# A change to a kernel

A Trainium2 kernel in raw Bass. Each change is traced through the code before it is run; then its result is given, and at the end why.

## The inputs

From the reference program:

~~~python
kernel_name = 'mk_gnn_resnorm_d2_gnn_r32_443ba5'
~~~

The reference program's inputs, by name, type and shape:

~~~text
x: float32 [3125, 128]
src: int32 [50000]
dst: int32 [50000]
edge_type_4: int32 [50000]
edge_weight: float32 [50000]
L0_gnn_W1: float32 [4, 128, 128]
L0_gnn_root1: float32 [128, 128]
L0_gnn_b1: float32 [128]
L0_gnn_W2: float32 [4, 128, 128]
L0_gnn_root2: float32 [128, 128]
L0_gnn_b2: float32 [128]
L1_gnn_W: float32 [256, 128]
L1_gnn_b: float32 [128]
~~~

## The kernel

This version passes the check below. Parts that the changes do not touch are left out, as marked.

~~~python
import numpy as np
import concourse.bass as bass
from concourse import mybir
from contextlib import ExitStack
N_NODES, FEAT, N_EDGES, RELS = 3125, 128, 50000, 4
P = 128
BLOCKS = -(-N_NODES // P)
NP = BLOCKS * P
TILES = -(-N_EDGES // P)
LAST_EDGES = N_EDGES - (TILES - 1) * P
U = 17
ITERS = TILES // U
HALVES = [(0, 9), (9, U)]
assert ITERS * U == TILES
EARLY_PASSES = 2
EARLY = U * EARLY_PASSES
BATCH = 2
EARLY_BATCHES = EARLY // BATCH
AHEAD = 5
EARLY_LOOPS = (EARLY_BATCHES - AHEAD) // 2
EARLY_END = EARLY_PASSES + EARLY_LOOPS
FIRST_PASS = [EARLY_PASSES, 0, 0]
BEFORE = [0, ITERS - EARLY_PASSES, 2 * ITERS - EARLY_PASSES]
assert EARLY == BATCH * (AHEAD + 2 * EARLY_LOOPS)
BANK = 512
WIN = 64
STRIDE = BANK - WIN
BANKS = -(-N_NODES // STRIDE)
DEG = BANKS * BANK
ALLN = BANKS * STRIDE
READY = [j * STRIDE // P for j in range(BANKS)] + [BLOCKS]
FINAL = [9, 13, 16, 18, 20, 22, ITERS]
SECOND = [0, 0, 4, 9, 13, 17, 21, BLOCKS]
SPREAD = [(3, range(0, 4)), (6, range(4, BANKS))]
BEGUN = [[], [], [1], [2], [3], [], [4, 5, 6, 0]]
assert len(FINAL) == len(BEGUN) == BANKS and max(b - a for a, b in zip(READY, READY[1:])) <= 4
assert all(s <= r for s, r in zip(SECOND, READY))
STAGES = 4
EARLY_BANKS = 3
assert EARLY_BANKS + BATCH + 1 < BANKS and EARLY_END < FINAL[0]
X_PARTS = [(0, 4 * P), (4 * P, 12 * P), (12 * P, NP)]
EPS = 1e-5
def build(nc, x, x_rows, srcs, dsts, types, weights, w1, root1, b1, w2, root2, b2, w3, b3, out):
    fp32, bf16, i32 = mybir.dt.float32, mybir.dt.bfloat16, mybir.dt.int32
    ALU, ACT, AX = mybir.AluOpType, mybir.ActivationFunctionType, mybir.AxisListType
    tables = [nc.dram_tensor(f"table{n}", (NP, RELS * FEAT if n < 2 else FEAT), fp32, kind="Internal").ap()
              for n in range(3)]
    rows = [t.rearrange("n (r f) -> (n r) f", f=FEAT) for t in tables[:2]] + [tables[2]]
    with ExitStack() as ctx:
        def sb(name, shape, dt=fp32):
            return ctx.enter_context(nc.sbuf_tensor(name, shape, dt))
        def sem(name):
            return ctx.enter_context(nc.semaphore(name))
# ... lines 54 to 60 left out
        wtop = sb("wtop", [P, FEAT])
        wbot = sb("wbot", [P, FEAT])
# ... lines 63 to 65 left out
        ident = sb("ident", [P, P])
# ... lines 67 to 71 left out
        dst_f = sb("dst_f", [P, TILES])
        base_f = sb("base_f", [P, TILES])
        rel_f = sb("rel_f", [P, TILES])
        bank_f = sb("bank_f", [P, TILES])
        idx12 = sb("idx12", [P, TILES], i32)
        w12 = sb("w12", [P, TILES])
        real = sb("real", [P, 1])
        col_i = sb("col_i", [1, TILES], i32)
        deg_col_i = sb("deg_col_i", [1, TILES], i32)
        col_t = sb("col_t", [1, TILES])
        ext = sb("ext", [P, 4])
        outside = sb("outside", [P, BANKS + 1])
        is_type = sb("is_type", [P, RELS, EARLY])
        ext_all = sb("ext_all", [P, 4])
        scale2 = sb("scale2", [P, 2])
        ok_f = sb("ok_f", [1, 2])
        ok_i = sb("ok_i", [1, 1], i32)
        idx_slot = sb("idx_slot", [P, U], i32)
        msg = sb("msg", [P, U, FEAT])
        sel = sb("sel", [P, U, WIN])
        hit_sel = sb("hit_sel", [P, U, WIN], bf16)
# ... lines 93 to 102 left out
        x_t = sb("x_t", [P, NP])
        h_t = sb("h_t", [P, NP])
        z_t = sb("z_t", [P, NP])
        node_rows = sb("node_rows", [P, 2 * BLOCKS, FEAT])
        x2_nm = node_rows[:, 0:BLOCKS, :]
        u_nm = node_rows[:, BLOCKS:2 * BLOCKS, :]
        early = node_rows[:, 0:EARLY, :]
        x2_t = sb("x2_t", [P, NP])
        deg_sb = sb("deg_sb", [8, BANK])
        deg_x = sb("deg_x", [P, BANKS, STRIDE])
# ... lines 113 to 116 left out
        rstd = sb("rstd", [P, BLOCKS])
        nmr = sb("nmr", [P, BLOCKS])
        ps = ctx.enter_context(nc.psum_tensor("ps", [P, 8 * BANK], fp32))
        acc = ps[:, 0:BANKS * BANK].rearrange("p (j c) -> p j c", c=BANK)
        def tail_of(t):
            return t[:, 0:ALLN].rearrange("p (j c) -> p j c", c=STRIDE)[:, 1:BANKS, 0:WIN]
# ... lines 123 to 128 left out
        s_early_ahead, s_early_rest = sem("s_early_ahead"), sem("s_early_rest")
# ... lines 130 to 134 left out
        s_tab_mm, s_tab_sb = sem("s_tab_mm"), sem("s_tab_sb")
# ... lines 136 to 143 left out
        s_z, s_zn, s_stat, s_std, s_rstd, s_x2 = (
            sem("s_z"), sem("s_zn"), sem("s_stat"), sem("s_std"), sem("s_rstd"), sem("s_x2"))
        s_x2t_mm, s_x2t, s_dx, s_sp, s_u = sem("s_x2t_mm"), sem("s_x2t"), sem("s_dx"), sem("s_sp"), sem("s_u")
        s_ov, s_sig, s_sn, s_stat2, s_std2, s_rstd2, s_y, s_out = (
            sem("s_ov"), sem("s_sig"), sem("s_sn"), sem("s_stat2"), sem("s_std2"), sem("s_rstd2"),
            sem("s_y"), sem("s_out"))
        block = ctx.enter_context(nc.Block())
        def stops(layer):
            found = [(p, "final", j) for j, p in enumerate(FINAL)]
            return sorted(found + [(p, "spread", banks) for p, banks in SPREAD] * (layer == 1), key=lambda s: s[0])
        FIRST_PIECE = [0, BLOCKS, 2 * BLOCKS, 2 * BLOCKS + BANKS]
        def table_done(layer, slot):
            return 16 * len([n for n in range(FIRST_PIECE[layer + 1]) if n % STAGES == slot])
        @block.sync
        def _(sp):
            sp.dma_start(wall[0][:, :, :], w1.rearrange("r i o -> i r o")).then_inc(s_ld_w1, 16)
            for n, (lo, hi) in enumerate(X_PARTS):
                sp.dma_start(x_t[:, lo:hi], x[:, lo:hi]).then_inc(s_ld_x[n], 16)
                if n == 0:
                    sp.dma_start(dst_i[:, :], dsts).then_inc(s_ld_dst, 16)
            sp.dma_start(root[0][:, :], root1).then_inc(s_ld_w, 16)
            sp.dma_start(bias[0][:, :], b1.rearrange("(f a) -> f a", a=1)).then_inc(s_ld_w, 16)
            sp.dma_start(wall[1][:, :, :], w2.rearrange("r i o -> i r o")).then_inc(s_ld_w, 16)
            sp.dma_start(root[1][:, :], root2).then_inc(s_ld_w, 16)
            sp.dma_start(bias[1][:, :], b2.rearrange("(f a) -> f a", a=1)).then_inc(s_ld_w, 16)
            sp.dma_start(wtop[:, :], w3[0:FEAT, :]).then_inc(s_ld_w, 16)
            sp.dma_start(wbot[:, :], w3[FEAT:2 * FEAT, :]).then_inc(s_ld_w, 16)
            sp.dma_start(b3_all[:, :], b3.rearrange("(a f) -> a f", a=1).to_broadcast([P, FEAT])).then_inc(s_ld_w, 16)
            for layer in range(3):
                for n in range(FIRST_PIECE[layer], FIRST_PIECE[layer + 1]):
                    sp.wait_ge(s_tab_sb, n + 1)
                    b = n - FIRST_PIECE[layer]
                    if layer < 2:
                        dest, piece = tables[layer][b * P:(b + 1) * P, :], stage[:, n % STAGES, :]
                    else:
                        dest = tables[2][READY[b] * P:READY[b + 1] * P, :].rearrange("(q p) f -> p q f", p=P)
                        piece = stage[:, n % STAGES, 0:(READY[b + 1] - READY[b]) * FEAT].rearrange("p (q f) -> p q f", f=FEAT)
                    sp.dma_start(dest, piece).then_inc(s_tab_out[n % STAGES], 16)
            count = 0
            for j in range(BANKS):
                sp.wait_ge(s_y, READY[j + 1])
                lo, hi = READY[j], min(READY[j + 1], N_NODES // P)
                sp.dma_start(out[lo * P:hi * P, :].rearrange("(b p) f -> p b f", p=P),
                             x2_nm[:, lo:hi, :]).then_inc(s_out, 16)
                count += 1
            sp.dma_start(out[(BLOCKS - 1) * P:N_NODES, :],
                         x2_nm[0:N_NODES - (BLOCKS - 1) * P, BLOCKS - 1, :]).then_inc(s_out, 16)
            count += 1
            sp.wait_ge(s_out, 16 * count)
        @block.gpsimd
        def _(pool):
            nc.gpsimd.memset(ident[:, :], 0.0).then_inc(s_clear, 1)
            nc.gpsimd.memset(row_sel[:, :, :], 0.0).then_inc(s_clear, 1)
            nc.gpsimd.iota(iota[:, 0:WIN], [[1, WIN]], base=0, channel_multiplier=0,
                           allow_small_or_imprecise_dtypes=True).then_inc(s_const, 1)
            nc.gpsimd.iota(part[:, :], [[0, 1]], base=0, channel_multiplier=1,
                           allow_small_or_imprecise_dtypes=True).then_inc(s_const, 1)
            pool.wait_ge(s_clear, 2)
            nc.gpsimd.affine_select(out=ident[:, :], in_=ident[:, :], compare_op=ALU.not_equal, fill=1.0,
                                    base=0, pattern=[[-1, P]], channel_multiplier=1).then_inc(s_const, 1)
            nc.gpsimd.affine_select(out=row_sel[:, :, :], in_=row_sel[:, :, :], compare_op=ALU.not_equal,
                                    fill=1.0, base=0, pattern=[[-1, BANKS], [0, P]],
                                    channel_multiplier=1).then_inc(s_const, 1)
            def early_rows(lo, hi, done):
                for t in range(lo, hi):
                    pool.indirect_dma_start(early[:, t, :], None, x_rows,
                                            bass.IndirectOffsetOnAxis(src_i[:, t:t + 1], 0)).then_inc(done, 16)
            pool.wait_ge(s_ld_src, 16)
            early_rows(0, AHEAD * BATCH, s_early_ahead)
            pool.wait_ge(s_ext, 4)
            nc.gpsimd.partition_all_reduce(ext_all[:, :], ext[:, :], P, bass.bass_isa.ReduceOp.max)\
                .then_inc(s_ext_all, 1)
            early_rows(AHEAD * BATCH, EARLY, s_early_rest)
            for layer in range(3):
                for n in range(STAGES):
                    pool.wait_ge(s_tab_out[n], table_done(layer, n))
                with pool.Fori(0, ITERS - FIRST_PASS[layer]) as i:
                    for half, (lo, hi) in enumerate(HALVES):
                        pool.wait_ge(s_idx, 2 * i + (2 * BEFORE[layer] + half + 1))
                        pool.sem_inc(s_gate, 1)
                        for k in range(lo, hi):
                            pool.indirect_dma_start(
                                msg[:, k, :], None, rows[layer],
                                bass.IndirectOffsetOnAxis(idx_slot[:, k:k + 1], 0)).then_inc(s_msg[k], 16)
        @block.scalar
        def _(act):
# ... lines 230 to 232 left out
            def table_piece(n):
                bank = n % 2
                act.wait_ge(s_tab_mm, n + 1)
                if n >= STAGES:
                    act.wait_ge(s_tab_out[n % STAGES], 16 * (n // STAGES))
                nc.scalar.copy(stage[:, n % STAGES, :], ps[:, bank * BANK:(bank + 1) * BANK])\
                    .then_inc(s_tab_sb, 1)
            def half_indices(layer, i, lo, hi):
                table = idx12 if layer < 2 else src_i
                act.wait_ge(s_used, U * i + (U * BEFORE[layer] + hi))
                nc.scalar.copy(idx_slot[:, lo:hi], table[:, bass.ds(U * i + (U * FIRST_PASS[layer] + lo), hi - lo)])\
                    .then_inc(s_idx, 1)
            def indices(layer, start, end):
                with act.Fori(start - FIRST_PASS[layer], end - FIRST_PASS[layer]) as i:
                    for lo, hi in HALVES:
                        half_indices(layer, i, lo, hi)
            def early_batch(batch, slot):
                nc.scalar.copy(early_now[:, :, :], early[:, bass.ds(batch * BATCH, BATCH), :]).then_inc(s_early_now, 1)
                act.wait_ge(s_early_tr, batch + 1)
                nc.scalar.copy(early_t[:, slot, :], acc[:, BANKS - 1, 0:BATCH * P]).then_inc(s_early_t, 1)
            for n in range(BLOCKS):
                table_piece(n)
            def softplus():
                act.wait_ge(s_x2, BLOCKS)
                nc.scalar.activation(u_nm[:, :, :], x2_nm[:, :, :], ACT.Exp).then_inc(s_sp, 1)
                act.wait_ge(s_sp, 1)
                nc.scalar.activation(u_nm[:, :, :], u_nm[:, :, :], ACT.Ln, bias=1.0).then_inc(s_sp, 1)
            def norm(j, stat, std, ready, source, done):
                lo, hi = READY[j], READY[j + 1]
                act.wait_ge(stat, j + 1)
                nc.scalar.activation(rstd[:, lo:hi], mv[:, lo:hi, 1], ACT.Sqrt, bias=eps[:, 0:1]).then_inc(std, 1)
                act.wait_ge(ready, j + 1)
                for b in range(lo, hi):
                    nc.scalar.activation(x2_nm[:, b, :], source(b), ACT.Identity,
                                         bias=nmr[:, b:b + 1], scale=rstd[:, b:b + 1]).then_inc(done, 1)
            def final(layer, j):
                lo = 0 if j == 0 else WIN
                if layer == 0:
                    act.wait_ge(s_bank_read, j + 1)
                    nc.scalar.activation(h_t[:, j * STRIDE + lo:(j + 1) * STRIDE], acc[:, j, lo:STRIDE],
                                         ACT.Relu, bias=bias[0][:, 0:1]).then_inc(s_h_act, 1)
                    for b in range(SECOND[j], SECOND[j + 1]):
                        table_piece(BLOCKS + b)
                elif layer == 1:
                    norm(j, s_stat, s_std, s_rstd,
                         lambda b: ps[:, DEG + (b - READY[j]) * P:DEG + (b - READY[j] + 1) * P], s_x2)
                else:
                    act.wait_ge(s_ov, j + 1)
                    if j > 0:
                        nc.scalar.activation(z_t[:, j * STRIDE:j * STRIDE + WIN], shared2[:, j - 1, :],
                                             ACT.Sigmoid).then_inc(s_sig, 1)
                    nc.scalar.activation(z_t[:, j * STRIDE + lo:(j + 1) * STRIDE], acc[:, j, lo:STRIDE],
                                         ACT.Sigmoid).then_inc(s_sig, 1)
                    norm(j, s_stat2, s_std2, s_rstd2, lambda b: u_nm[:, b, :], s_y)
            def spread(banks):
                for d in banks:
                    act.wait_ge(s_deg_mm, d + 1)
                    nc.scalar.copy(deg_x[:, d, :], ps[:, DEG:DEG + STRIDE]).then_inc(s_deg_b, 1)
            act.wait_ge(s_edges, 3)
            sorted_flag = act.value_load(ok_i[0:1, 0:1], min_val=0, max_val=1)
            for layer in range(3):
                if layer == 0:
                    indices(0, EARLY_PASSES, EARLY_PASSES + 1)
                with act.If(sorted_flag == 1):
                    at = 0
                    if layer == 0:
                        act.wait_ge(s_early_ahead, 16 * AHEAD * BATCH)
                        for b in range(AHEAD):
                            early_batch(b, b % 2)
                        act.wait_ge(s_early_rest, 16 * (EARLY - AHEAD * BATCH))
                        with act.Fori(0, EARLY_LOOPS) as i:
                            for half, (lo, hi) in enumerate(HALVES):
# ... lines 305 to 317 left out
                with act.Else():
                    if layer == 0:
                        act.wait_ge(s_early_ahead, 16 * AHEAD * BATCH)
                        act.wait_ge(s_early_rest, 16 * (EARLY - AHEAD * BATCH))
                        for b in range(EARLY_BATCHES):
                            early_batch(b, b % 2)
# ... lines 324 to 330 left out
        def _(dve):
            chain = [0]
            def link(ins):
                chain[0] += 1
                ins.then_inc(s_order, 1)
                dve.wait_ge(s_order, chain[0])
            V = nc.vector
# ... lines 338 to 342 left out
            V.memset(h_t[:, ALLN:NP], 0.0).then_inc(s_const, 1)
            V.memset(z_t[:, ALLN:NP], 0.0).then_inc(s_const, 1)
            dve.wait_ge(s_ld_dst, 16)
            V.tensor_copy(dst_f[:, :], dst_i[:, :]).then_inc(s_dstf, 1)
            dve.wait_ge(s_ld_src, 16)
            dve.wait_ge(s_ld_e, 32)
            link(V.scalar_tensor_tensor(idx12[:, :], src_i[:, :], float(RELS), typ_i[:, :], ALU.mult, ALU.add))
            V.reduce_max(ext[:, 0:1], ew[:, :], axis=AX.X).then_inc(s_ext, 1)
            V.tensor_reduce(ext[:, 1:2], ew[:, :], AX.X, ALU.min, negate=True).then_inc(s_ext, 1)
            dve.wait_ge(s_base_mm, 1)
            link(V.tensor_copy(base_f[:, :], ps[:, DEG:DEG + TILES]))
            link(V.tensor_tensor(rel_f[:, :], dst_f[:, :], base_f[:, :], ALU.subtract))
            V.reduce_max(ext[:, 2:3], rel_f[:, :], axis=AX.X).then_inc(s_ext, 1)
            link(V.tensor_reduce(outside[:, BANKS - 1:BANKS], rel_f[:, :], AX.X, ALU.min, negate=True))
            for j in range(BANKS - 1):
                link(V.tensor_reduce(outside[:, j:j + 1], dst_f[:, U * FINAL[j]:TILES], AX.X, ALU.min, negate=True))
                link(V.tensor_scalar_add(outside[:, j:j + 1], outside[:, j:j + 1], float(STRIDE * (j + 1))))
            link(V.reduce_max(outside[:, BANKS:BANKS + 1], dst_f[:, 0:U * EARLY_END], axis=AX.X))
            link(V.tensor_scalar_add(outside[:, BANKS:BANKS + 1], outside[:, BANKS:BANKS + 1],
                                     float(1 - STRIDE * EARLY_BANKS)))
            V.reduce_max(ext[:, 3:4], outside[:, :], axis=AX.X).then_inc(s_ext, 1)
            for r in range(RELS):
                V.tensor_single_scalar(is_type[:, r, :], typ_i[:, 0:EARLY], float(r), ALU.is_equal)\
                    .then_inc(s_order, 1)
                chain[0] += 1
            link(V.tensor_single_scalar(bank_f[:, :], base_f[:, :], float(STRIDE), ALU.is_ge))
            for j in range(2, BANKS):
                link(V.scalar_tensor_tensor(bank_f[:, :], base_f[:, :], float(STRIDE * j), bank_f[:, :],
                                            ALU.is_ge, ALU.add))
            V.scalar_tensor_tensor(col_i[:, :], bank_f[0:1, :], float(WIN), base_f[0:1, :], ALU.mult, ALU.add)\
                .then_inc(s_edges, 1)
            link(V.scalar_tensor_tensor(col_t[:, :], bank_f[0:1, :], -float(STRIDE), base_f[0:1, :],
                                        ALU.mult, ALU.add))
            V.tensor_scalar_add(deg_col_i[:, :], col_t[:, :], float(DEG)).then_inc(s_edges, 1)
            dve.wait_ge(s_const, 10)
            link(V.tensor_single_scalar(real[:, :], part[:, :], float(LAST_EDGES), ALU.is_lt))
# ... lines 379 to 392 left out
            sorted_flag = dve.value_load(ok_i[0:1, 0:1], min_val=0, max_val=1)
            def select(layer, t, n, sel_to, hit_to, bank_to, hit, hits, done):
                tiles, wide = bass.ds(t, n), [P, n, WIN]
                columns = iota[:, 0:WIN].unsqueeze(1).to_broadcast(wide)
                rel = rel_f[:, tiles].unsqueeze(2).to_broadcast(wide)
                if layer == 2:
                    V.tensor_tensor(sel_to, columns, rel, ALU.is_equal).then_inc(done, 1)
                    return
                V.tensor_tensor(hit_to, columns, rel, ALU.is_equal).then_inc(hit, 1)
# ... lines 402 to 406 left out
                V.tensor_tensor(sel_to, hit_to, w12[:, tiles].unsqueeze(2).to_broadcast(wide), ALU.mult)\
                    .then_inc(done, 1)
            def half_near(layer, i, half):
                lo, hi = HALVES[half]
                dve.wait_ge(s_used, U * i + (U * BEFORE[layer] + hi))
                hits = 4 * i + 2 * (half + 1) if layer == 0 else 2 * i + (4 * BEFORE[1] + half + 1)
                select(layer, U * i + (U * FIRST_PASS[layer] + lo), hi - lo, sel[:, lo:hi, :], hit_sel[:, lo:hi, :],
                       deg_bank[:, lo:hi, :], s_hit, hits, s_sel)
            def near(layer, start, end):
                with dve.Fori(start - FIRST_PASS[layer], end - FIRST_PASS[layer]) as i:
                    for half in range(2):
                        half_near(layer, i, half)
            def early_place(batch, m):
                return early[:, bass.ds(batch * BATCH + m, 1), :].rearrange("p a f -> p (a f)")
            def early_messages(batch, place):
                for m in range(BATCH):
                    dve.wait_ge(s_early_mm, BATCH * batch + (m + 1))
                    for r in range(RELS):
# ... lines 425 to 428 left out
                        else:
                            dve.wait_ge(s_early_part, (RELS - 1) * BATCH * batch + ((RELS - 1) * m + r))
                            last = V.scalar_tensor_tensor(place(batch, m), product, holds, place(batch, m),
                                                          ALU.mult, ALU.add)
                        last.then_inc(s_early_msg if r == RELS - 1 else s_early_part, 1)
            def early_near(batch, slot):
                dve.wait_ge(s_early_used, BATCH * batch + (U - BATCH))
                select(0, batch * BATCH, BATCH, early_sel[:, slot, :, :], early_hit_sel[:, slot, :, :],
                       early_deg_bank[:, slot, :, :], s_early_hit, 2 * batch + 2, s_early_sel)
                early_messages(batch, lambda batch, m: early_msg[:, slot, m, :])
            def wide(layer, early_tiles=False):
                first = 0 if early_tiles else U * FIRST_PASS[layer]
                before = 0 if early_tiles else U * BEFORE[layer]
                used = s_early_used if early_tiles else s_used
                with dve.Fori(0, EARLY_PASSES if early_tiles else ITERS - FIRST_PASS[layer]) as i:
                    for k in range(U):
                        done = k if k == 0 else k - 1
                        dve.wait_ge(used, U * i + (before + U + done))
                        if early_tiles:
                            V.tensor_copy(early_msg[:, 0, k % 2, :].unsqueeze(1), early[:, bass.ds(U * i + k, 1), :])\
                                .then_inc(s_early_sel, 1)
                        dst = dst_f[:, bass.ds(U * i + (first + k), 1)]
                        if layer == 2:
                            V.tensor_scalar(wide_sel[:, k % 2, :], iota[:, :], dst, None, ALU.is_equal)\
                                .then_inc(s_sel, 1)
                        else:
                            V.tensor_scalar(wide_sel[:, k % 2, :], iota[:, :], dst,
                                            w12[:, bass.ds(U * i + (first + k), 1)], ALU.is_equal, ALU.mult)\
                                .then_inc(s_early_sel if early_tiles else s_sel, 1)
                        if layer == 0:
                            V.tensor_scalar(wide_deg[:, k % 2, :], iota[:, :], dst, None, ALU.is_equal)\
                                .then_inc(s_early_hit if early_tiles else s_hit, 1)
            def statistics(j, source, done):
                lo, hi = READY[j], READY[j + 1]
                for b in range(lo, hi):
                    last = V.bn_stats(stats[:, b, :], source(b))
                    if b < hi - 1:
                        last.then_inc(s_order, 1)
                        chain[0] += 1
                link(last)
                for b in range(lo, hi):
                    last = V.bn_aggr(mv[:, b, :], stats[:, b, :])
                    if b < hi - 1:
                        last.then_inc(s_order, 1)
                        chain[0] += 1
                last.then_inc(done, 1)
            def inverse(j, std, done):
                lo, hi = READY[j], READY[j + 1]
                dve.wait_ge(std, j + 1)
                link(V.reciprocal(rstd[:, lo:hi], rstd[:, lo:hi]))
                V.scalar_tensor_tensor(nmr[:, lo:hi], mv[:, lo:hi, 0], -1.0, rstd[:, lo:hi],
                                       ALU.mult, ALU.mult).then_inc(done, 1)
            def final(layer, j):
                dve.wait_ge(s_sum, BANKS * layer + j + 1)
                nodes = slice(j * STRIDE, (j + 1) * STRIDE)
                first = slice(j * STRIDE, j * STRIDE + WIN)
                common = acc[:, j, STRIDE:BANK]
                if layer == 0:
                    if j < BANKS - 1:
                        last = V.tensor_scalar(shared[:, j, :], common, bias[0][:, 0:1], None, ALU.add)
                        if j == 0:
# ... lines 490 to 498 left out
                elif layer == 1:
                    if j < BANKS - 1:
                        link(V.tensor_copy(shared[:, j, :], common))
                    last = V.scalar_tensor_tensor(z_t[:, nodes], acc[:, j, 0:STRIDE], bias[1][:, 0:1],
                                                  x_t[:, nodes], ALU.add, ALU.add)
                    if j > 0:
                        link(last)
                        last = V.tensor_tensor(z_t[:, first], z_t[:, first], shared[:, j - 1, :], ALU.add)
                    last.then_inc(s_z, 1)
                    dve.wait_ge(s_zn, j + 1)
                    statistics(j, lambda b: ps[:, DEG + (b - READY[j]) * P:DEG + (b - READY[j] + 1) * P], s_stat)
                    inverse(j, s_std, s_rstd)
                    dve.wait_ge(s_x2t_mm, j + 1)
                    V.tensor_copy(x2_t[:, READY[j] * P:READY[j + 1] * P], ps[:, 0:(READY[j + 1] - READY[j]) * P])\
                        .then_inc(s_x2t, 1)
                    n, k = 2 * BLOCKS + j, READY[j + 1] - READY[j]
                    dve.wait_ge(s_tab_mm, n + 1)
                    dve.wait_ge(s_tab_out[n % STAGES], 16 * (n // STAGES))
                    V.tensor_tensor(stage[:, n % STAGES, 0:k * FEAT].rearrange("p (q f) -> p q f", f=FEAT),
                                    ps[:, DEG:DEG + k * FEAT].rearrange("p (q f) -> p q f", f=FEAT),
                                    b3_all[:, :].unsqueeze(1).to_broadcast([P, k, FEAT]), ALU.add)\
                        .then_inc(s_tab_sb, 1)
                    for d in BEGUN[j]:
                        dve.wait_ge(s_deg_b, d + 1)
                        dve.wait_ge(s_x2t, j + 1)
                        V.tensor_tensor(deg_x[:, d, :], deg_x[:, d, :], x2_t[:, d * STRIDE:(d + 1) * STRIDE],
                                        ALU.mult).then_inc(s_dx, 1)
                else:
                    if j == 0:
# ... lines 528 to 535 left out
                    if j > 0:
                        V.tensor_tensor(shared2[:, j - 1, :], acc[:, j, 0:WIN], shared[:, j - 1, :], ALU.add)\
                            .then_inc(s_ov, 1)
                    dve.wait_ge(s_sn, j + 1)
                    lo, hi = READY[j], READY[j + 1]
                    link(V.tensor_tensor(u_nm[:, lo:hi, :],
                                         ps[:, DEG:DEG + (hi - lo) * P].rearrange("p (b f) -> p b f", f=P),
                                         u_nm[:, lo:hi, :], ALU.add))
                    statistics(j, lambda b: u_nm[:, b, :], s_stat2)
                    inverse(j, s_std2, s_rstd2)
            wide_iotas = 0
            for layer in range(3):
                chain_before = chain[0]
                with dve.If(sorted_flag == 1):
                    at = 0
                    if layer == 0:
                        for b in range(AHEAD - 1):
                            early_near(b, b % 2)
                        half_near(0, 0, 0)
# ... lines 555 to 568 left out
                with dve.Else():
                    chain[0] = chain_before
                    if layer == 0:
# ... lines 572 to 581 left out
                        wide(0, early_tiles=True)
                        dve.wait_ge(s_early_used, U + EARLY)
                    wide(layer)
                    for j in range(BANKS):
                        final(layer, j)
                if layer == 0:
                    dve.wait_ge(s_deg_sum, 1)
                    V.tensor_copy(deg_sb[:, :], ps[0:8, DEG:DEG + BANK]).then_inc(s_deg, 1)
                elif layer == 1:
                    dve.wait_ge(s_x2, BLOCKS)
        @block.tensor
        def _(pe):
            T = nc.tensor
            def table_product(n, source, weight):
                b = n % BLOCKS
                if n >= 2:
                    pe.wait_ge(s_tab_sb, n - 1)
                T.matmul(ps[:, (n % 2) * BANK:(n % 2 + 1) * BANK], source[:, b * P:(b + 1) * P],
                         weight[:, :, :].rearrange("p r f -> p (r f)"), start=True, stop=True).then_inc(s_tab_mm, 1)
            def clear(j, rows=P):
                T.matmul(ps[0:rows, j * BANK:(j + 1) * BANK], zeros[:, 0:rows], zeros[:, :], start=True, stop=False,
                         skip_group_check=True)
            def close(j, rows=P):
                return T.matmul(ps[0:rows, j * BANK:(j + 1) * BANK], zeros[:, 0:rows], zeros[:, :], start=False,
                                stop=True, skip_group_check=True)
            def transposes(source, lo, hi, column):
                for b in range(lo, hi):
                    last = T.transpose(ps[:, column + (b - lo) * P:column + (b - lo + 1) * P], source(b), ident[:, :])
                return last
            def bases():
                pe.wait_ge(s_const, 10)
                pe.wait_ge(s_dstf, 1)
                T.matmul(ps[:, DEG:DEG + TILES], ones_row[:, :], dst_f[0:1, :], start=True, stop=True)\
                    .then_inc(s_base_mm, 1)
# ... lines 616 to 628 left out
            def registers(values, least, most):
                return nc.values_load_multi_w_load_instructions(
                    values, engines=[mybir.EngineType.PE], min_val=least, max_val=most,
                    skip_runtime_bounds_check_because="worked out from destinations, which are nodes")[1]
            def root_term(layer, source, j):
                clear(j)
                T.matmul(acc[:, j, 0:STRIDE], root[layer][:, :], source[:, j * STRIDE:(j + 1) * STRIDE],
                         start=False, stop=False, skip_group_check=True)
            def half_near(layer, i, half):
                lo, hi = HALVES[half]
                first = U * i + (U * FIRST_PASS[layer] + lo)
                cols = registers(col_i[0:1, bass.ds(first, hi - lo)], 0, BANKS * BANK - WIN)
                if layer == 0:
                    deg_cols = registers(deg_col_i[0:1, bass.ds(first, hi - lo)], DEG, 8 * BANK - WIN)
                pe.wait_ge(s_sel, 2 * i + (2 * BEFORE[layer] + half + 1))
                for k in range(lo, hi):
                    pe.wait_ge(s_msg[k], 16 * i + 16 * (BEFORE[layer] + 1))
                    last = T.matmul(ps[:, bass.ds(cols[k - lo], WIN)], msg[:, k, :], sel[:, k, :],
                                    start=False, stop=False, skip_group_check=True)
                    if layer == 0:
                        last = T.matmul(ps[0:8, bass.ds(deg_cols[k - lo], WIN)], deg_bank[:, k, :],
                                        hit_sel[:, k, :], start=False, stop=False, skip_group_check=True)
                    last.then_inc(s_used, 1)
            def near(layer, start, end):
                with pe.Fori(start - FIRST_PASS[layer], end - FIRST_PASS[layer]) as i:
                    for half in range(2):
                        half_near(layer, i, half)
            def early_transposes(batch):
                pe.wait_ge(s_early_now, batch + 1)
                if isinstance(batch, int) and batch == 0:
                    pass
                else:
                    pe.wait_ge(s_early_t, batch)
                for m in range(BATCH):
                    last = T.transpose(acc[:, BANKS - 1, m * P:(m + 1) * P], early_now[:, m, :], ident[:, :])
                last.then_inc(s_early_tr, 1)
            def early_products(batch, slot, first=False):
                pe.wait_ge(s_early_t, batch + 1)
                for m in range(BATCH):
                    if not first:
                        pe.wait_ge(s_early_msg, BATCH * batch + (m + 1 - BATCH))
                    T.matmul(acc[:, EARLY_BANKS + m, :], early_t[:, slot, m * P:(m + 1) * P],
                             wall[0][:, :, :].rearrange("p r f -> p (r f)"), start=True, stop=True)\
                        .then_inc(s_early_mm, 1)
            def early_sums(batch, slot):
                cols = registers(col_i[0:1, bass.ds(batch * BATCH, BATCH)], 0, BANKS * BANK - WIN)
                deg_cols = registers(deg_col_i[0:1, bass.ds(batch * BATCH, BATCH)], DEG, 8 * BANK - WIN)
                pe.wait_ge(s_early_sel, batch + 1)
                pe.wait_ge(s_early_msg, BATCH * batch + BATCH)
                for m in range(BATCH):
                    T.matmul(ps[0:8, bass.ds(deg_cols[m], WIN)], early_deg_bank[:, slot, m, :],
                             early_hit_sel[:, slot, m, :], start=False, stop=False, skip_group_check=True)
                    T.matmul(ps[:, bass.ds(cols[m], WIN)], early_msg[:, slot, m, :], early_sel[:, slot, m, :],
                             start=False, stop=False, skip_group_check=True).then_inc(s_early_used, 1)
            def wide(layer, early_tiles=False):
                with pe.Fori(0, EARLY_PASSES if early_tiles else ITERS - FIRST_PASS[layer]) as i:
                    for k in range(U):
                        if early_tiles:
                            message = early_msg[:, 0, k % 2, :]
                            pe.wait_ge(s_early_sel, 2 * U * i + 2 * (k + 1))
                            pe.wait_ge(s_early_hit, U * i + (k + 1))
                        else:
                            message = msg[:, k, :]
                            pe.wait_ge(s_msg[k], 16 * i + 16 * (BEFORE[layer] + 1))
                            pe.wait_ge(s_sel, U * i + (U * BEFORE[layer] + k + 1))
                            if layer == 0:
                                pe.wait_ge(s_hit, U * i + (k + 1))
                        for j in range(BANKS):
                            c = slice(j * STRIDE, (j + 1) * STRIDE)
                            last = T.matmul(acc[:, j, 0:STRIDE], message, wide_sel[:, k % 2, c],
                                            start=False, stop=False, skip_group_check=True)
                            if layer == 0:
                                last = T.matmul(ps[0:8, DEG:DEG + STRIDE], bank_col[:, j, :], wide_deg[:, k % 2, c],
                                                start=False, stop=False, skip_group_check=True)
                        last.then_inc(s_early_used if early_tiles else s_used, 1)
            def spread(banks):
                pe.wait_ge(s_deg, 1)
                for d in banks:
                    if d > 0:
                        pe.wait_ge(s_deg_b, d)
                    last = T.matmul(ps[:, DEG:DEG + STRIDE], row_sel[:, d, :], deg_sb[:, 0:STRIDE],
                                    start=True, stop=(d == 0), skip_group_check=True)
                    if d > 0:
                        last = T.matmul(ps[:, DEG:DEG + WIN], row_sel[:, d - 1, :], deg_sb[:, STRIDE:BANK],
                                        start=False, stop=True, skip_group_check=True)
                    last.then_inc(s_deg_mm, 1)
            def final(layer, j):
                close(j).then_inc(s_sum, 1)
                lo, hi = READY[j], READY[j + 1]
                if layer == 0:
                    if j == BANKS - 1:
                        close(BANKS, 8).then_inc(s_deg_sum, 1)
                    if j > 0:
                        pe.wait_ge(s_h_act, j + 1)
                        pe.wait_ge(s_h_dve, j)
                        for b in range(SECOND[j], SECOND[j + 1]):
                            table_product(BLOCKS + b, h_t, wall[1])
                    if j > 1:
                        root_term(1, h_t, j)
                elif layer == 1:
                    pe.wait_ge(s_z, j + 1)
                    pe.wait_ge(s_deg_b, BANKS)
                    pe.wait_ge(s_tab_sb, 2 * BLOCKS + j)
                    transposes(lambda b: z_t[:, b * P:(b + 1) * P], lo, hi, DEG).then_inc(s_zn, 1)
                    pe.wait_ge(s_x2, hi)
                    transposes(lambda b: x2_nm[:, b, :], lo, hi, 0).then_inc(s_x2t_mm, 1)
                    pe.wait_ge(s_x2t, j + 1)
                    for b in range(lo, hi):
                        last = T.matmul(ps[:, DEG + (b - lo) * P:DEG + (b - lo + 1) * P],
                                        x2_t[:, b * P:(b + 1) * P], wtop[:, :], start=True, stop=True)
                    last.then_inc(s_tab_mm, 1)
                    for n, d in enumerate(BEGUN[j]):
                        pe.wait_ge(s_dx, sum(map(len, BEGUN[:j])) + n + 1)
                        clear(d)
                        T.matmul(acc[:, d, 0:STRIDE], wbot[:, :], deg_x[:, d, :],
                                 start=False, stop=False, skip_group_check=True)
                else:
                    pe.wait_ge(s_sig, 2 * j + 1)
                    if j > 0:
                        pe.wait_ge(s_stat2, j)
                    transposes(lambda b: z_t[:, b * P:(b + 1) * P], lo, hi, DEG).then_inc(s_sn, 1)
            def sums(layer):
                with pe.If(sorted_flag == 1):
                    at = 0
                    if layer == 0:
                        clear(BANKS, 8)
                        for j in range(EARLY_BANKS):
                            root_term(0, x_t, j)
                        for b in range(AHEAD):
                            early_transposes(b)
                            if b > 0:
                                early_products(b - 1, (b - 1) % 2, first=(b == 1))
                            if b > 1:
                                early_sums(b - 2, b % 2)
                        with pe.Fori(0, EARLY_LOOPS) as i:
                            for half in range(2):
                                half_near(0, i, half)
                                slot = (AHEAD + half) % 2
                                early_transposes(2 * i + (AHEAD + half))
                                early_products(2 * i + (AHEAD + half - 1), 1 - slot)
                                early_sums(2 * i + (AHEAD + half - 2), slot)
                        b = EARLY_BATCHES
                        early_products(b - 1, (b - 1) % 2)
                        early_sums(b - 2, b % 2)
                        early_sums(b - 1, (b - 1) % 2)
                        for j in range(EARLY_BANKS, BANKS):
                            root_term(0, x_t, j)
                        at = EARLY_END
                    for passes, what, arg in stops(layer):
                        near(layer, at, passes)
                        at = passes
                        final(layer, arg) if what == "final" else spread(arg)
                with pe.Else():
                    if layer == 0:
                        for b in range(EARLY_BATCHES):
                            early_transposes(b)
                            early_products(b, b % 2, first=(b == 0))
                        pe.wait_ge(s_early_msg, EARLY)
                        clear(BANKS, 8)
                        for j in range(BANKS):
                            root_term(0, x_t, j)
                        wide(0, early_tiles=True)
                    wide(layer)
                    for _, what, arg in stops(layer):
                        final(layer, arg) if what == "final" else spread(arg)
            pe.wait_ge(s_tab_sb, FIRST_PIECE[1])
            sums(0)
            pe.wait_ge(s_tab_sb, FIRST_PIECE[2])
            for j in range(2):
                root_term(1, h_t, j)
            sums(1)
            sums(2)
def edges_by_tile(a):
    return np.ascontiguousarray(np.pad(np.asarray(a), (0, TILES * P - N_EDGES), mode="edge").reshape(TILES, P).T)
def kernel(x, src, dst, edge_type_4, edge_weight, L0_gnn_W1, L0_gnn_root1, L0_gnn_b1, L0_gnn_W2, L0_gnn_root2,
# ... lines 804 to 816 left out
    for name, a in laid.items():
        a = np.ascontiguousarray(a)
        arrays[f"in_{name}"] = a
        args.append(nc.dram_tensor(f"in_{name}", a.shape, mybir.dt.from_np(a.dtype), kind="ExternalInput").ap())
    args.append(nc.dram_tensor("out_y", (N_NODES, FEAT), mybir.dt.float32, kind="ExternalOutput").ap())
# ... lines 822 to 825 left out
~~~

## The check

Each version is built for the chip and then run in the instruction-level simulator with its race detector on. The run must end, and the outputs must be finite and agree with the reference within bounds. A version can fail by a data race, a semaphore race, a deadlock, NaN or inf, wrong values, a read of memory that it has not written, or a refusal by the build. The simulator fills memory that was never written with NaN and refuses most reads of bytes that still belong to an earlier tile.

## Change 1, to the kernel above

~~~diff
--- before.py
+++ after.py
@@ -37,6 +37,7 @@
 assert all(s <= r for s, r in zip(SECOND, READY))
 STAGES = 4
 EARLY_BANKS = 3
+BEGIN = [(EARLY_END, EARLY_BANKS), (EARLY_END + 1, EARLY_BANKS + 2)]
 assert EARLY_BANKS + BATCH + 1 < BANKS and EARLY_END < FINAL[0]
 X_PARTS = [(0, 4 * P), (4 * P, 12 * P), (12 * P, NP)]
 EPS = 1e-5
@@ -80,7 +81,7 @@
         deg_col_i = sb("deg_col_i", [1, TILES], i32)
         col_t = sb("col_t", [1, TILES])
         ext = sb("ext", [P, 4])
-        outside = sb("outside", [P, BANKS + 1])
+        outside = sb("outside", [P, BANKS + len(BEGIN)])
         is_type = sb("is_type", [P, RELS, EARLY])
         ext_all = sb("ext_all", [P, 4])
         scale2 = sb("scale2", [P, 2])
@@ -154,6 +155,12 @@
         FIRST_PIECE = [0, BLOCKS, 2 * BLOCKS, 2 * BLOCKS + BANKS]
         def table_done(layer, slot):
             return 16 * len([n for n in range(FIRST_PIECE[layer + 1]) if n % STAGES == slot])
+        def shared_norm(lo, hi):
+            return lo + (hi - lo + 1) // 2
+        def z_block(j, b):
+            lo, mid = READY[j], shared_norm(READY[j], READY[j + 1])
+            column = DEG + (b - lo) * P if b < mid else (b - mid) * P
+            return ps[:, column:column + P]
         @block.sync
         def _(sp):
             sp.dma_start(wall[0][:, :, :], w1.rearrange("r i o -> i r o")).then_inc(s_ld_w1, 16)
@@ -210,10 +217,11 @@
                                             bass.IndirectOffsetOnAxis(src_i[:, t:t + 1], 0)).then_inc(done, 16)
             pool.wait_ge(s_ld_src, 16)
             early_rows(0, AHEAD * BATCH, s_early_ahead)
+            early_rows(AHEAD * BATCH, U, s_early_rest)
             pool.wait_ge(s_ext, 4)
             nc.gpsimd.partition_all_reduce(ext_all[:, :], ext[:, :], P, bass.bass_isa.ReduceOp.max)\
                 .then_inc(s_ext_all, 1)
-            early_rows(AHEAD * BATCH, EARLY, s_early_rest)
+            early_rows(U, EARLY, s_early_rest)
             for layer in range(3):
                 for n in range(STAGES):
                     pool.wait_ge(s_tab_out[n], table_done(layer, n))
@@ -262,7 +270,7 @@
                 act.wait_ge(stat, j + 1)
                 nc.scalar.activation(rstd[:, lo:hi], mv[:, lo:hi, 1], ACT.Sqrt, bias=eps[:, 0:1]).then_inc(std, 1)
                 act.wait_ge(ready, j + 1)
-                for b in range(lo, hi):
+                for b in range(lo, shared_norm(lo, hi)):
                     nc.scalar.activation(x2_nm[:, b, :], source(b), ACT.Identity,
                                          bias=nmr[:, b:b + 1], scale=rstd[:, b:b + 1]).then_inc(done, 1)
             def final(layer, j):
@@ -275,7 +283,7 @@
                         table_piece(BLOCKS + b)
                 elif layer == 1:
                     norm(j, s_stat, s_std, s_rstd,
-                         lambda b: ps[:, DEG + (b - READY[j]) * P:DEG + (b - READY[j] + 1) * P], s_x2)
+                         lambda b: z_block(j, b), s_x2)
                 else:
                     act.wait_ge(s_ov, j + 1)
                     if j > 0:
@@ -357,9 +365,10 @@
             for j in range(BANKS - 1):
                 link(V.tensor_reduce(outside[:, j:j + 1], dst_f[:, U * FINAL[j]:TILES], AX.X, ALU.min, negate=True))
                 link(V.tensor_scalar_add(outside[:, j:j + 1], outside[:, j:j + 1], float(STRIDE * (j + 1))))
-            link(V.reduce_max(outside[:, BANKS:BANKS + 1], dst_f[:, 0:U * EARLY_END], axis=AX.X))
-            link(V.tensor_scalar_add(outside[:, BANKS:BANKS + 1], outside[:, BANKS:BANKS + 1],
-                                     float(1 - STRIDE * EARLY_BANKS)))
+            for n, (passes, banks) in enumerate(BEGIN):
+                above = outside[:, BANKS + n:BANKS + n + 1]
+                link(V.reduce_max(above, dst_f[:, 0:U * passes], axis=AX.X))
+                link(V.tensor_scalar_add(above, above, float(1 - STRIDE * banks)))
             V.reduce_max(ext[:, 3:4], outside[:, :], axis=AX.X).then_inc(s_ext, 1)
             for r in range(RELS):
                 V.tensor_single_scalar(is_type[:, r, :], typ_i[:, 0:EARLY], float(r), ALU.is_equal)\
@@ -472,12 +481,16 @@
                         last.then_inc(s_order, 1)
                         chain[0] += 1
                 last.then_inc(done, 1)
-            def inverse(j, std, done):
+            def norm(j, std, ready, source, done):
                 lo, hi = READY[j], READY[j + 1]
                 dve.wait_ge(std, j + 1)
                 link(V.reciprocal(rstd[:, lo:hi], rstd[:, lo:hi]))
                 V.scalar_tensor_tensor(nmr[:, lo:hi], mv[:, lo:hi, 0], -1.0, rstd[:, lo:hi],
-                                       ALU.mult, ALU.mult).then_inc(done, 1)
+                                       ALU.mult, ALU.mult).then_inc(ready, 1)
+                dve.wait_ge(ready, j + 1)
+                for b in range(shared_norm(lo, hi), hi):
+                    V.tensor_scalar(x2_nm[:, b, :], source(b), rstd[:, b:b + 1], nmr[:, b:b + 1], ALU.mult, ALU.add)\
+                        .then_inc(done, 1)
             def final(layer, j):
                 dve.wait_ge(s_sum, BANKS * layer + j + 1)
                 nodes = slice(j * STRIDE, (j + 1) * STRIDE)
@@ -506,8 +519,8 @@
                         last = V.tensor_tensor(z_t[:, first], z_t[:, first], shared[:, j - 1, :], ALU.add)
                     last.then_inc(s_z, 1)
                     dve.wait_ge(s_zn, j + 1)
-                    statistics(j, lambda b: ps[:, DEG + (b - READY[j]) * P:DEG + (b - READY[j] + 1) * P], s_stat)
-                    inverse(j, s_std, s_rstd)
+                    statistics(j, lambda b: z_block(j, b), s_stat)
+                    norm(j, s_std, s_rstd, lambda b: z_block(j, b), s_x2)
                     dve.wait_ge(s_x2t_mm, j + 1)
                     V.tensor_copy(x2_t[:, READY[j] * P:READY[j + 1] * P], ps[:, 0:(READY[j + 1] - READY[j]) * P])\
                         .then_inc(s_x2t, 1)
@@ -542,7 +555,7 @@
                                          ps[:, DEG:DEG + (hi - lo) * P].rearrange("p (b f) -> p b f", f=P),
                                          u_nm[:, lo:hi, :], ALU.add))
                     statistics(j, lambda b: u_nm[:, b, :], s_stat2)
-                    inverse(j, s_std2, s_rstd2)
+                    norm(j, s_std2, s_rstd2, lambda b: u_nm[:, b, :], s_y)
             wide_iotas = 0
             for layer in range(3):
                 chain_before = chain[0]
@@ -712,6 +725,23 @@
                         last = T.matmul(ps[:, DEG:DEG + WIN], row_sel[:, d - 1, :], deg_sb[:, STRIDE:BANK],
                                         start=False, stop=True, skip_group_check=True)
                     last.then_inc(s_deg_mm, 1)
+            def second_steps(j):
+                lo, hi = READY[j], READY[j + 1]
+                def transpose_x2():
+                    pe.wait_ge(s_x2, hi)
+                    transposes(lambda b: x2_nm[:, b, :], lo, hi, 0).then_inc(s_x2t_mm, 1)
+                def third_table():
+                    pe.wait_ge(s_x2t, j + 1)
+                    for b in range(lo, hi):
+                        last = T.matmul(ps[:, DEG + (b - lo) * P:DEG + (b - lo + 1) * P],
+                                        x2_t[:, b * P:(b + 1) * P], wtop[:, :], start=True, stop=True)
+                    last.then_inc(s_tab_mm, 1)
+                    for n, d in enumerate(BEGUN[j]):
+                        pe.wait_ge(s_dx, sum(map(len, BEGUN[:j])) + n + 1)
+                        clear(d)
+                        T.matmul(acc[:, d, 0:STRIDE], wbot[:, :], deg_x[:, d, :],
+                                 start=False, stop=False, skip_group_check=True)
+                return transpose_x2, third_table
             def final(layer, j):
                 close(j).then_inc(s_sum, 1)
                 lo, hi = READY[j], READY[j + 1]
@@ -729,19 +759,9 @@
                     pe.wait_ge(s_z, j + 1)
                     pe.wait_ge(s_deg_b, BANKS)
                     pe.wait_ge(s_tab_sb, 2 * BLOCKS + j)
-                    transposes(lambda b: z_t[:, b * P:(b + 1) * P], lo, hi, DEG).then_inc(s_zn, 1)
-                    pe.wait_ge(s_x2, hi)
-                    transposes(lambda b: x2_nm[:, b, :], lo, hi, 0).then_inc(s_x2t_mm, 1)
-                    pe.wait_ge(s_x2t, j + 1)
                     for b in range(lo, hi):
-                        last = T.matmul(ps[:, DEG + (b - lo) * P:DEG + (b - lo + 1) * P],
-                                        x2_t[:, b * P:(b + 1) * P], wtop[:, :], start=True, stop=True)
-                    last.then_inc(s_tab_mm, 1)
-                    for n, d in enumerate(BEGUN[j]):
-                        pe.wait_ge(s_dx, sum(map(len, BEGUN[:j])) + n + 1)
-                        clear(d)
-                        T.matmul(acc[:, d, 0:STRIDE], wbot[:, :], deg_x[:, d, :],
-                                 start=False, stop=False, skip_group_check=True)
+                        last = T.transpose(z_block(j, b), z_t[:, b * P:(b + 1) * P], ident[:, :])
+                    last.then_inc(s_zn, 1)
                 else:
                     pe.wait_ge(s_sig, 2 * j + 1)
                     if j > 0:
@@ -771,13 +791,25 @@
                         early_products(b - 1, (b - 1) % 2)
                         early_sums(b - 2, b % 2)
                         early_sums(b - 1, (b - 1) % 2)
-                        for j in range(EARLY_BANKS, BANKS):
+                        for j in range(BEGIN[0][1], BEGIN[1][1]):
                             root_term(0, x_t, j)
-                        at = EARLY_END
+                        half_near(0, EARLY_LOOPS, 0)
+                        root_term(0, x_t, BEGIN[1][1])
+                        half_near(0, EARLY_LOOPS, 1)
+                        for j in range(BEGIN[1][1] + 1, BANKS):
+                            root_term(0, x_t, j)
+                        at = EARLY_END + 1
                     for passes, what, arg in stops(layer):
-                        near(layer, at, passes)
-                        at = passes
+                        if passes > at:
+                            near(layer, at, passes)
+                            at = passes
                         final(layer, arg) if what == "final" else spread(arg)
+                        if layer == 1 and what == "final":
+                            for half, step in enumerate(second_steps(arg)):
+                                if passes < ITERS:
+                                    half_near(1, passes, half)
+                                    at = passes + 1
+                                step()
                 with pe.Else():
                     if layer == 0:
                         for b in range(EARLY_BATCHES):
@@ -791,6 +823,9 @@
                     wide(layer)
                     for _, what, arg in stops(layer):
                         final(layer, arg) if what == "final" else spread(arg)
+                        if layer == 1 and what == "final":
+                            for step in second_steps(arg):
+                                step()
             pe.wait_ge(s_tab_sb, FIRST_PIECE[1])
             sums(0)
             pe.wait_ge(s_tab_sb, FIRST_PIECE[2])
~~~

### Trace

1. Hunks in order.
 - `BEGIN` = [(8,3),(9,5)]; `outside` widens from 8 to 9 columns.
 - `shared_norm` and `z_block` place layer 1 blocks in bank 7 (DEG) or bank 0.
 - Pool splits the late `early_rows` around `s_ext`.
 - ACT `norm` covers only lo..mid, with source `z_block`.
 - DVE fills two limit columns; `inverse` becomes `norm`, writing x2_nm mid..hi and incrementing `s_x2`/`s_y`.
 - PE: `second_steps` leaves `final`; z transposes go to `z_block`.
 - PE layer 0: pass 8 runs between root terms. Layer 1: `half_near` runs before each second step. The Else branch runs the steps plainly.

2. Constants. BLOCKS = 25, BANKS = 7, TILES = 391, ITERS = 23, READY = [0,3,7,10,14,17,21,25]. EARLY = 34, EARLY_BATCHES = 17, EARLY_LOOPS = 6, EARLY_END = 8, FINAL = [9,13,16,18,20,22,23].

3. `outside`: columns 0..5 come from the loop, 6 from rel_f, 7 and 8 from `BEGIN`. All nine are written before `V.reduce_max(ext[:, 3:4], outside[:, :]...)`, and each write is linked. `s_ext` still gets four increments. Closed.

4. Pool: `s_early_rest` gets 7 DMAs for tiles 10..16 and 17 for 17..33, 24 in all. ACT waits 16 * (34-10) = 384, the full count, so no partial count is relied on. The added DMAs wait for nothing but `s_ld_src`, already met.

5. Layer 0 on PE. After the early work: root terms 3 and 4, `half_near(0, 6, 0)`, root term 5, `half_near(0, 6, 1)`, root term 6. With i = 6, first = 17*6 + 34 = 136, which is pass 8. Is a bank touched before its root term? The second limit forces the maximum destination of passes 0..8 below 2240, so bases lie in banks 0..4, cleared by then. Banks 3 and 4 held early products; `pe.wait_ge(s_early_msg, BATCH * batch + BATCH)` for the last batch shows DVE has read them. Bank 6 held transposes, whose reader ACT is covered by `s_early_t`. Then at = 9, and stop 9 skips `near` because 9 > 9 is false. The count of passes is unbroken: s_sel wanted is 2*6+1 and 2*6+2.

6. Layer 1 passes on PE. Stops: spread 3, spread 6, final 9, 13, 16, 18, 20, 22, 23. At 9: near 6..9, final 0, half 0 of pass 9, x2 transposes, half 1, third table, at = 10. At 13: near 10..13. At 22: near 21..22, then pass 22 by halves, at = 23. At 23: no near, no halves, both steps. Every pass is done once, in order, so s_sel, s_msg and s_used values match those of `near`.

7. Can the inserted halves deadlock? PE at half 0 of pass 9 wants s_sel >= 2*9 + 42 + 1 = 61 and the messages. DVE in `final(1, 0)` waits for `s_x2t_mm` >= 1, which PE gives only after half 0, and for `s_tab_mm`, given only after half 1. ACT in `norm` also needs DVE. So DVE must have issued the selection of pass 9 before entering final 0. The wait of DVE and ACT, `s_used` >= U*i + (U*BEFORE + hi), counts from a starting credit (the early twin waits `U - BATCH` at batch 0), so one pass ahead is permitted: pass 9 needs only pass 8 used, which PE finishes before final 0. Printed signs of such a lead are `indices(0, EARLY_PASSES, EARLY_PASSES + 1)` and DVE's `half_near(0, 0, 0)` before its loop. The stop loops of ACT and DVE are among the left-out lines, so the lead in layer 1 is not shown; this stays as the main uncertainty.

8. Bank use in layer 1 final. For j = 0: lo, mid, hi = 0, 2, 3; blocks 0,1 go to DEG columns 0 and 128, block 2 to bank 0 column 0. For j = 1: 3, 5, 7, blocks 5,6 to bank 0. For j = 6: 21, 23, 25. May bank 0 be overwritten at j = 0? DVE's copy of `common` is linked and the last read carries `s_z`; PE waits `s_z` >= 1. Later gathered tiles have destinations >= 448, so they write bank 1 or above.

9. Collisions: ACT normalizes from bank 7 while DVE normalizes from bank 0. The Trainium skill's PSUM page says even two readers of one bank and quadrant collide; here the banks differ. DVE statistics read both banks, but ACT reads only after `ready` = j + 1, which follows. The inserted PE halves write banks j+1 and up, away from 0 and 7. x2 transposes enter bank 0 after `pe.wait_ge(s_x2, hi)`, which needs DVE's own reads counted. The next z transposes wait for `s_tab_sb` >= 50 + j (DEG freed) and follow `s_x2t` (bank 0 freed). `clear(0)` comes only with BEGUN[6], after `s_x2t` >= 7 and `s_dx`.

10. Shared counters. For `s_x2` >= hi, can ACT's blocks of j + 1 stand in for DVE's of j? ACT j + 1 needs `s_stat` j + 2, which DVE reaches only after `s_x2t_mm` j + 1, itself behind `s_x2` >= hi. Closed by that wait. For `s_y` >= READY[j+1], ACT's j + 1 increments need `s_stat2` = j + 2 and `s_rstd2` = j + 2 from DVE instructions queued after the j `tensor_scalar`s. The PSUM page gives VectorE strict FIFO, and a queue order alone is not a visibility fence. Yet each `link` in between is a wait on a later DVE increment; the engine runs one instruction through after another, and the DVE drain noted in the skill keeps the j writes ahead. The old single-engine count on `s_y` also needs increments in engine order. No alternative set of increments is found.

11. New DVE operands: `V.tensor_scalar(x2_nm, source, rstd, nmr, mult, add)` has one tensor input, PSUM or SBUF, and two fp32 [P,1] scalars of one dtype. rstd is linked after reciprocal; nmr is covered by `dve.wait_ge(ready, j + 1)`. In layer 2, x2_nm is still read by softplus' Exp; ACT waits `s_sp` before Ln and only later gives `s_std2`, on which DVE waits, provided softplus precedes layer 2's finals (its call is left out). rstd reuse in layer 2 follows ACT's `s_x2` >= 25 in softplus.

12. Link counts: the new `norm` has one link, as `inverse` had, on both sides of If/Else. In Else, the steps follow each final as before, with no halves. Twelve unrolled layer 1 halves load registers outside a Fori; whether registers are released there is not shown, a small build risk.

13. Weighing: no certain fault appears. The riskiest new access is DVE's PSUM read of bank 0 beside ACT's read of bank 7, closed by `z_block`, with `pe.wait_ge(s_x2, hi)` guarding the overwrite. The remaining doubt is step 7's lead, on which the printed credits agree. The version is expected to pass; a hang would be the first alternative.

Verdict before the run: it passes the check (chance of passing: 75 in 100).

### Result

The version passed the check.

## Why change 1 passed

A near version failed with a data race:

~~~text
PsumBankConflict: PSUM bank conflict (core 0): Activation READ(ps) and the earlier DVE READ(ps) both use PSUM bank 7, partitions 0-31, and nothing orders them: the earlier instruction is DVE instruction #441 and engine Activation is only synchronized with DVE instructions through #440.
[cut]
~~~

From that version to this one:

~~~diff
--- before.py
+++ after.py
@@ -158,4 +158,8 @@
         def shared_norm(lo, hi):
             return lo + (hi - lo + 1) // 2
+        def z_block(j, b):
+            lo, mid = READY[j], shared_norm(READY[j], READY[j + 1])
+            column = DEG + (b - lo) * P if b < mid else (b - mid) * P
+            return ps[:, column:column + P]
         @block.sync
         def _(sp):
@@ -280,5 +284,5 @@
                 elif layer == 1:
                     norm(j, s_stat, s_std, s_rstd,
-                         lambda b: ps[:, DEG + (b - READY[j]) * P:DEG + (b - READY[j] + 1) * P], s_x2)
+                         lambda b: z_block(j, b), s_x2)
                 else:
                     act.wait_ge(s_ov, j + 1)
@@ -516,7 +520,6 @@
                     last.then_inc(s_z, 1)
                     dve.wait_ge(s_zn, j + 1)
-                    z_block = lambda b: ps[:, DEG + (b - READY[j]) * P:DEG + (b - READY[j] + 1) * P]
-                    statistics(j, z_block, s_stat)
-                    norm(j, s_std, s_rstd, z_block, s_x2)
+                    statistics(j, lambda b: z_block(j, b), s_stat)
+                    norm(j, s_std, s_rstd, lambda b: z_block(j, b), s_x2)
                     dve.wait_ge(s_x2t_mm, j + 1)
                     V.tensor_copy(x2_t[:, READY[j] * P:READY[j + 1] * P], ps[:, 0:(READY[j + 1] - READY[j]) * P])\
@@ -757,5 +760,7 @@
                     pe.wait_ge(s_deg_b, BANKS)
                     pe.wait_ge(s_tab_sb, 2 * BLOCKS + j)
-                    transposes(lambda b: z_t[:, b * P:(b + 1) * P], lo, hi, DEG).then_inc(s_zn, 1)
+                    for b in range(lo, hi):
+                        last = T.transpose(z_block(j, b), z_t[:, b * P:(b + 1) * P], ident[:, :])
+                    last.then_inc(s_zn, 1)
                 else:
                     pe.wait_ge(s_sig, 2 * j + 1)
~~~

It holds because the two engines that now share the normalization read different PSUM banks. ACT reads blocks lo to mid and DVE reads blocks mid to hi of the same transposed z, and after `ready` reaches j + 1 nothing orders those reads against each other. `z_block` sends `b < mid` to `DEG + (b - lo) * P`, bank 7, and the rest to `(b - mid) * P`, bank 0.

The near version had the same split of work, but DVE's `z_block` lambda and ACT's own lambda both read their blocks at `DEG + (b - READY[j]) * P`. The message names an Activation read and a DVE read of `ps`, both in bank 7, with Activation synchronized only through DVE instruction #440 and the read being #441. Likely #440 is the `nmr` write that carries `ready` and #441 is DVE's first normalizing `V.tensor_scalar`. The deciding rule is in the message and on the Trainium skill's PSUM page: two engines may not access one bank and quadrant at once, reads included.

Bank 0 is free for this. PE puts z blocks there only after `pe.wait_ge(s_z, j + 1)`, and the x2 transposes overwrite it only after `pe.wait_ge(s_x2, hi)`, which counts DVE's share of the blocks too.

On a chip. No chip run of this version is shown, and a pass in the simulator leaves that open.

The trace in hindsight. The forecast was right; step 9 decided it, naming bank 7 against bank 0 and the read against read rule.
The constants of step 2 recount correctly.
Step 10 leans loosely on the drain, which the skill's VectorE page calls no visibility fence; the waits in `link` do not count the j writes themselves, so the argument rests on VectorE's strict FIFO order, each `link` waiting on a DVE instruction queued after those writes.
Step 7's lead of DVE and ACT in layer 1 rested on left-out lines, as did softplus' place in step 11; the run settles both, and step 12's register doubt, for the simulator.

To carry over. When one engine's PSUM reads are split between ACT and DVE, check that the two shares lie in different banks or quadrants or are ordered by a wait, since two reads of one bank also conflict.
